# A change to a kernel

A Trainium2 kernel in Tile. Each change is traced through the code before it is run; then its result is given, and at the end why.

## The kernel

This version passes the check below.

~~~python
from contextlib import ExitStack
import concourse.bass as bass
import concourse.tile as tile
from concourse import mybir
from concourse.masks import make_identity
from concourse._compat import with_exitstack
F32 = mybir.dt.float32
I32 = mybir.dt.int32
AF = mybir.ActivationFunctionType
ALU = mybir.AluOpType
AX = mybir.AxisListType
P = 128
@with_exitstack
def kernel_body(
    ctx: ExitStack,
    tc: tile.TileContext,
    xT: bass.AP,
    ids0: bass.AP,
    ids1: bass.AP,
    a0: bass.AP,
    b0: bass.AP,
    w: bass.AP,
    wr: bass.AP,
    a1: bass.AP,
    b1: bass.AP,
    outT: bass.AP,
):
    nc = tc.nc
    D, NT = xT.shape
    O = outT.shape[0]
    NC = D // P
    NO = O // P
    E = wr.shape[2]
    R = P // E
    NB = ids1.shape[1]
    SEQ = NT // NB
    TB = 512
    NBLK = NT // TB
    NSUP = NBLK // 2
    BPB = TB // SEQ
    RANK = P // BPB
    NJ = TB // P
    HC = NC // 2
    HO = O // 2
    CG = 32
    NG = P // CG
    GT = TB // NG
    LANG_BIAS = 5.0
    SCALING = 2.0
    const = ctx.enter_context(tc.tile_pool(name="const", bufs=1))
    xpool = ctx.enter_context(tc.tile_pool(name="x", bufs=4))
    gpool = ctx.enter_context(tc.tile_pool(name="gather", bufs=2))
    one = ctx.enter_context(tc.tile_pool(name="one", bufs=1))
    small = ctx.enter_context(tc.tile_pool(name="small", bufs=2))
    hpool = ctx.enter_context(tc.tile_pool(name="hg", bufs=2))
    opool = ctx.enter_context(tc.tile_pool(name="o", bufs=2))
    ps_l = ctx.enter_context(tc.tile_pool(name="ps_l", bufs=4, space=bass.MemoryType.PSUM))
    ps_a = ctx.enter_context(tc.tile_pool(name="ps_a", bufs=2, space=bass.MemoryType.PSUM))
    ps_b = ctx.enter_context(tc.tile_pool(name="ps_b", bufs=2, space=bass.MemoryType.PSUM))
    ids_sb = const.tile([P, NBLK], I32, name="ids_sb")
    nc.sync.dma_start(ids_sb, ids0)
    pcol = const.tile([P, 1], I32, name="pcol")
    nc.gpsimd.iota(pcol, pattern=[[0, 1]], base=0, channel_multiplier=1)
    rcol_i = const.tile([P, 1], I32, name="rcol_i")
    nc.vector.tensor_scalar(rcol_i, pcol, RANK - 1, None, ALU.bitwise_and)
    rcol = const.tile([P, 1], F32, name="rcol")
    nc.vector.tensor_copy(rcol, rcol_i)
    idx = const.tile([P, NBLK], I32, name="idx")
    nc.vector.tensor_scalar(idx, ids_sb, float(RANK), rcol, ALU.mult, ALU.add)
    ga_t, gb_t, x_t = {}, {}, {}
    def gather(k):
        gb_t[k] = one.tile([P, D], F32, tag="gb", name=f"gb_{k}")
        nc.gpsimd.indirect_dma_start(
            out=gb_t[k],
            out_offset=None,
            in_=b0,
            in_offset=bass.IndirectOffsetOnAxis(ap=idx[:, k : k + 1], axis=0),
        )
        ga_t[k] = gpool.tile([P, D], F32, tag="ga", name=f"ga_{k}")
        nc.gpsimd.indirect_dma_start(
            out=ga_t[k],
            out_offset=None,
            in_=a0,
            in_offset=bass.IndirectOffsetOnAxis(ap=idx[:, k : k + 1], axis=0),
        )
    def load(k):
        x_t[k] = xpool.tile([P, NC, TB], F32, tag="x", name=f"x_{k}")
        h = NC // 2
        for i in range(2):
            nc.sync.dma_start(
                x_t[k][:, i * h : (i + 1) * h, :],
                xT[i * h * P : (i + 1) * h * P, k * TB : (k + 1) * TB].rearrange(
                    "(c p) t -> p c t", p=P
                ),
            )
    gather(0)
    load(0)
    gather(1)
    ids1_sb = const.tile([E, NB], I32, name="ids1_sb")
    nc.sync.dma_start(ids1_sb, ids1)
    wr_c = const.tile([P, NC, E], F32, name="wr_c")
    nc.sync.dma_start(wr_c, wr)
    a1_sb = const.tile([P, NC, P], F32, name="a1_sb")
    nc.sync.dma_start(a1_sb, a1)
    load(1)
    a_q = {}
    b1_sb = const.tile([P, O], F32, name="b1_sb")
    for i, j in ((1, 0), (1, 1), (0, 0), (0, 1)):
        a_q[i, j] = const.tile([P, HC, HO], F32, name=f"w_{i}{j}")
        nc.sync.dma_start(
            a_q[i, j], w[:, j * HC : (j + 1) * HC, i * HO : (i + 1) * HO]
        )
    nc.sync.dma_start(b1_sb, b1)
    ident = const.tile([P, P], F32, name="ident")
    make_identity(nc, ident)
    half_i = const.tile([P, 1], I32, name="half_i")
    nc.vector.tensor_scalar(half_i, pcol, RANK, None, ALU.bitwise_and)
    half = const.tile([P, 1], F32, name="half")
    nc.vector.tensor_copy(half, half_i)
    mask = const.tile([P, GT], F32, name="mask")
    nc.gpsimd.memset(mask[:, :SEQ], 0.0)
    nc.gpsimd.memset(mask[:, SEQ:], float(RANK))
    nc.vector.tensor_scalar(mask, mask, half, None, ALU.is_equal)
    wr_sb = const.tile([P, NC, CG], F32, name="wr_sb")
    nc.gpsimd.memset(wr_sb, 0.0)
    nc.gpsimd.tensor_copy(wr_sb[:, :, :E], wr_c)
    sel = const.tile([P, E], F32, name="sel")
    nc.gpsimd.memset(sel, 0.0)
    for gi in range(NG):
        nc.gpsimd.tensor_copy(
            sel[gi * CG : gi * CG + E, :], ident[gi * CG : gi * CG + E, gi * CG : gi * CG + E]
        )
    order_i = const.tile([P, NJ, E], I32, name="order_i")
    nc.gpsimd.iota(order_i, pattern=[[0, NJ], [-1, E]], base=E, channel_multiplier=0)
    order = const.tile([P, NJ, E], F32, name="order")
    nc.vector.tensor_copy(order, order_i)
    ecol = const.tile([E, 1], F32, name="ecol")
    nc.vector.tensor_copy(ecol, pcol[:E, :])
    lang = const.tile([E, NB], F32, name="lang")
    nc.vector.tensor_copy(lang, ids1_sb)
    bias = const.tile([P, NB], F32, name="bias")
    nc.gpsimd.memset(bias, 0.0)
    nc.vector.tensor_scalar(bias[:E, :], lang, ecol, LANG_BIAS, ALU.is_equal, ALU.mult)
    s_q = {n: const.tile([P, HC, HO], F32, name=f"s_{n}") for n in (1, 2, 4)}
    def weight_sums():
        for c in range(HC):
            nc.vector.tensor_tensor(s_q[1][:, c], a_q[1, 0][:, c], a_q[1, 1][:, c], ALU.add)
            nc.vector.tensor_tensor(a_q[1, 0][:, c], a_q[0, 0][:, c], a_q[1, 0][:, c], ALU.subtract)
            nc.vector.tensor_tensor(s_q[2][:, c], s_q[1][:, c], a_q[0, 0][:, c], ALU.subtract)
            nc.vector.tensor_tensor(s_q[4][:, c], a_q[0, 1][:, c], s_q[2][:, c], ALU.subtract)
        s_q[3] = a_q[1, 0]
    def first_of_max(logits, k, n):
        m = small.tile([P, NJ], F32, tag=f"m{n}", name=f"m{n}_{k}")
        nc.vector.tensor_reduce(m, logits, AX.X, ALU.max)
        c = small.tile([P, NJ, E], F32, tag=f"c{n}", name=f"c{n}_{k}")
        nc.vector.tensor_tensor(
            c, logits, m.unsqueeze(2).to_broadcast([P, NJ, E]), ALU.is_equal
        )
        nc.vector.tensor_tensor(c, c, order, ALU.mult)
        f = small.tile([P, NJ], F32, tag=f"f{n}", name=f"f{n}_{k}")
        nc.vector.tensor_reduce(f, c, AX.X, ALU.max)
        s = small.tile([P, NJ, E], F32, tag=f"s{n}", name=f"s{n}_{k}")
        nc.vector.tensor_tensor(s, c, f.unsqueeze(2).to_broadcast([P, NJ, E]), ALU.is_equal)
        return m, s
    def gates(k, lt):
        pl = ps_l.tile([P, NJ, E], F32, tag="l", name=f"pl_{k}")
        for j in range(NJ):
            nc.tensor.matmul(
                pl[:, j, :], lt[:, j * P : (j + 1) * P], sel, start=True, stop=True
            )
        l1 = small.tile([P, NJ, E], F32, tag="l1", name=f"l1_{k}")
        nc.vector.tensor_copy(l1, pl)
        m1, s1 = first_of_max(l1, k, 1)
        l2 = small.tile([P, NJ, E], F32, tag="l2", name=f"l2_{k}")
        nc.vector.scalar_tensor_tensor(l2, s1, -3.0e38, l1, ALU.mult, ALU.add)
        m2, s2 = first_of_max(l2, k, 2)
        d = small.tile([P, NJ], F32, tag="d", name=f"d_{k}")
        nc.vector.tensor_tensor(d, m2, m1, ALU.subtract)
        ex = small.tile([P, NJ], F32, tag="ex", name=f"ex_{k}")
        nc.scalar.activation(ex, d, AF.Exp)
        den = small.tile([P, NJ], F32, tag="den", name=f"den_{k}")
        nc.vector.tensor_scalar(den, ex, 1.0, None, ALU.add)
        w1 = small.tile([P, NJ], F32, tag="w1", name=f"w1_{k}")
        nc.vector.reciprocal(w1, den)
        nc.vector.tensor_scalar(w1, w1, SCALING, None, ALU.mult)
        w2 = small.tile([P, NJ], F32, tag="w2", name=f"w2_{k}")
        nc.vector.tensor_tensor(w2, ex, w1, ALU.mult)
        nc.vector.tensor_tensor(s1, s1, w1.unsqueeze(2).to_broadcast([P, NJ, E]), ALU.mult)
        nc.vector.tensor_tensor(s2, s2, w2.unsqueeze(2).to_broadcast([P, NJ, E]), ALU.mult)
        nc.vector.tensor_tensor(s1, s1, s2, ALU.add)
        g = one.tile([P, NJ * E, R], F32, tag="g", name=f"g_{k}")
        nc.vector.tensor_copy(
            g,
            s1.rearrange("p j e -> p (j e)").unsqueeze(2).to_broadcast([P, NJ * E, R]),
        )
        return g.rearrange("p (j e) r -> p j (e r)", j=NJ)
    hg_t, dhg_t = {}, {}
    def low_rank(k):
        st = {}
        per = TB // P
        def turn(g):
            def piece():
                if g == 0:
                    st["bt"] = one.tile([P, NC, P], F32, tag="bt", name=f"bt_{k}")
                pt = ps_l.tile([P, per, P], F32, tag="l", name=f"pt_{k}_{g}")
                for c in range(per):
                    cc = g * per + c
                    nc.tensor.transpose(pt[:, c, :], gb_t[k][:, cc * P : (cc + 1) * P], ident)
                nc.scalar.copy(st["bt"][:, g * per : (g + 1) * per, :], pt)
            return piece
        def project():
            pb = ps_l.tile([P, GT], F32, tag="l", name=f"pb_{k}")
            for c in range(NC):
                for gi in range(NG):
                    strip = slice(gi * CG, (gi + 1) * CG)
                    nc.tensor.matmul(
                        pb[strip, :],
                        st["bt"][:, c, strip],
                        x_t[k][:, c, gi * GT : (gi + 1) * GT],
                        start=(c == 0),
                        stop=(c == NC - 1),
                        tile_position=(0, gi * CG),
                    )
            st["bx"] = one.tile([P, GT], F32, tag="bx", name=f"bx_{k}")
            nc.vector.tensor_tensor(st["bx"], pb, mask, ALU.mult)
        def adapt(c0, n):
            def piece():
                px = [
                    ps_l.tile([P, n, GT], F32, tag="l", name=f"px_{k}_{c0}_{gi}")
                    for gi in range(NG)
                ]
                for c in range(n):
                    cc = c0 + c
                    for gi in range(NG):
                        strip = slice(gi * CG, (gi + 1) * CG)
                        nc.tensor.matmul(
                            px[gi][:, c, :],
                            ga_t[k][strip, cc * P : (cc + 1) * P],
                            st["bx"][strip, :],
                            start=True,
                            stop=True,
                            tile_position=(gi * CG, 0),
                        )
                for gi in range(NG):
                    xs = x_t[k][:, c0 : c0 + n, gi * GT : (gi + 1) * GT]
                    nc.vector.tensor_tensor(xs, px[gi], xs, ALU.add)
            return piece
        def route():
            plt = ps_l.tile([P, TB], F32, tag="l", name=f"plt_{k}")
            for c in range(NC):
                gi = c % NG
                nc.tensor.matmul(
                    plt[gi * CG : (gi + 1) * CG, :],
                    wr_sb[:, c, :],
                    x_t[k][:, c, :],
                    start=(c < NG),
                    stop=(c >= NC - NG),
                    tile_position=(0, gi * CG),
                )
            st["lt"] = one.tile([P, TB], F32, tag="lt", name=f"lt_{k}")
            nc.vector.tensor_tensor(
                st["lt"].rearrange("e (b s) -> e b s", b=BPB),
                plt.rearrange("e (b s) -> e b s", b=BPB),
                bias[:, k * BPB : (k + 1) * BPB].unsqueeze(2).to_broadcast([P, BPB, SEQ]),
                ALU.add,
            )
        def experts():
            ph = ps_l.tile([P, TB], F32, tag="l", name=f"ph_{k}")
            for c in range(NC):
                nc.tensor.matmul(
                    ph, a1_sb[:, c, :], x_t[k][:, c, :], start=(c == 0), stop=(c == NC - 1)
                )
            st["h"] = one.tile([P, TB], F32, tag="h", name=f"h_{k}")
            nc.scalar.copy(st["h"], ph)
        def gate():
            st["g"] = gates(k, st["lt"])
        def weigh():
            pg = ps_l.tile([P, NJ, P], F32, tag="l", name=f"pg_{k}")
            for j in range(NJ):
                nc.tensor.transpose(pg[:, j, :], st["g"][:, j, :], ident)
            hg_t[k] = hpool.tile([P, TB], F32, tag=f"hg{k % 2}", name=f"hg_{k}")
            nc.vector.tensor_tensor(
                hg_t[k], pg.rearrange("p j t -> p (j t)"), st["h"], ALU.mult
            )
            if k % 2 == 1:
                dhg_t[k // 2] = hpool.tile([P, TB], F32, tag="dhg", name=f"dhg_{k}")
                nc.vector.tensor_tensor(dhg_t[k // 2], hg_t[k - 1], hg_t[k], ALU.subtract)
        return (
            [turn(g) for g in range(NC // per)]
            + [project]
            + [adapt(c, per) for c in range(0, NC, per)]
            + [route, experts, gate, weigh]
        )
    def low_rank_pair(s):
        p0, p1 = low_rank(2 * s), low_rank(2 * s + 1)
        return (
            p0[:4] + p1[:2] + [p0[4], p1[2], p0[5], p1[3], p0[6], p0[7], p1[4]]
            + [p1[5], p1[6], p0[8], p1[7], p1[8]]
        )
    t_q = {n: one.tile([P, HC, TB], F32, name=f"t_{n}") for n in (2, 3, 4)}
    def token_sums(s):
        xa, xb = x_t[2 * s], x_t[2 * s + 1]
        t_q[1] = xb[:, :HC]
        for n, u, v in (
            (3, xb[:, HC:], xb[:, :HC]),
            (1, xb[:, :HC], xa[:, :HC]),
            (2, xb[:, HC:], t_q[1]),
            (4, xa[:, HC:], t_q[2]),
        ):
            for c in range(HC):
                nc.vector.tensor_tensor(t_q[n][:, c], u[:, c], v[:, c], ALU.subtract)
    def products(s, pieces):
        ka, kb = 2 * s, 2 * s + 1
        xa, xb = x_t[ka], x_t[kb]
        todo = list(pieces)
        n_slots = NO // 2 * 7
        done = [0, 0]
        def filler():
            done[0] += 1
            while done[1] < len(todo) * done[0] // n_slots:
                todo[done[1]]()
                done[1] += 1
        def product(ps, sw, tx, i, start, last=None):
            n = HC + (last is not None)
            for c in range(HC):
                nc.tensor.matmul(
                    ps,
                    sw[:, c, i * P : (i + 1) * P],
                    tx[:, c, :],
                    start=(start and c == 0),
                    stop=(c == n - 1),
                    skip_group_check=True,
                )
            if last is not None:
                o, hx = last
                nc.tensor.matmul(
                    ps, b1_sb[:, o * P : (o + 1) * P], hx, start=False, stop=True,
                    skip_group_check=True,
                )
            filler()
        def store(t, o, k):
            nc.sync.dma_start(outT[o * P : (o + 1) * P, k * TB : (k + 1) * TB], t)
        def out_tile(n, i):
            pool = opool if n < 3 else one
            return pool.tile([P, TB], F32, tag=f"o{n}", name=f"o{n}_{s}_{i}")
        for i0 in range(0, NO // 2, 2):
            pair = (i0, i0 + 1)
            a, b, u1, u2 = {}, {}, {}, {}
            for i in pair:
                a[i] = ps_a.tile([P, TB], F32, tag="a", name=f"pa_{s}_{i}")
                product(a[i], a_q[0, 0], xa[:, :HC], i, True)
                u1[i] = out_tile(1, i)
                nc.vector.tensor_tensor(u1[i], a[i], xa[:, i], ALU.add)
                c = ps_b.tile([P, TB], F32, tag="b", name=f"pc_{s}_{i}")
                product(c, a_q[0, 1], xa[:, HC:], i, True, (i, hg_t[ka]))
                nc.vector.tensor_tensor(u1[i], c, u1[i], ALU.add)
                store(u1[i], i, ka)
            for i in pair:
                product(a[i], s_q[2], t_q[2], i, False)
                u2[i] = out_tile(2, i)
                nc.vector.tensor_tensor(u2[i], a[i], xa[:, HC + i], ALU.add)
            for i in pair:
                b[i] = ps_b.tile([P, TB], F32, tag="b", name=f"pb_{s}_{i}")
                product(b[i], s_q[3], t_q[3], i, True, (NO // 2 + i, hg_t[kb]))
            for i in pair:
                product(a[i], s_q[1], t_q[1], i, False)
                u4 = out_tile(4, i)
                nc.vector.tensor_tensor(u4, a[i], xb[:, HC + i], ALU.add)
                nc.vector.tensor_tensor(u4, b[i], u4, ALU.add)
                store(u4, NO // 2 + i, kb)
            for i in pair:
                product(a[i], s_q[4], xb[:, HC:], i, False, (i, hg_t[kb]))
                u3 = out_tile(3, i)
                nc.vector.tensor_tensor(u3, a[i], t_q[1][:, i], ALU.add)
                nc.vector.tensor_tensor(u3, u3, xa[:, i], ALU.add)
                store(u3, i, kb)
            for i in pair:
                product(b[i], a_q[1, 1], t_q[4], i, False, (NO // 2 + i, dhg_t[s]))
                nc.vector.tensor_tensor(u2[i], b[i], u2[i], ALU.add)
                store(u2[i], NO // 2 + i, ka)
    first = low_rank_pair(0)
    for n, piece in enumerate(first):
        piece()
        if n == len(first) // 2:
            weight_sums()
    for s in range(NSUP):
        token_sums(s)
        pieces = []
        if s + 1 < NSUP:
            for k in (2 * s + 2, 2 * s + 3):
                gather(k)
                load(k)
            pieces = low_rank_pair(s + 1)
        products(s, pieces)
def kernel(x, itok_B_4_50, itok_B_0_7, L0_cond_A, L0_cond_B, L1_cond_W, L1_cond_Wr, L1_cond_A, L1_cond_B):
    import numpy as np
    import concourse.bacc as bacc
    from concourse.bass_utils import run_bass_kernel_spmd
    NB, SEQ, D = x.shape
    NT = NB * SEQ
    NA, _, RANK = L0_cond_A.shape
    O = L1_cond_W.shape[0]
    E, R, _ = L1_cond_A.shape
    NC = D // P
    BPB = 512 // SEQ
    NBLK = NB // BPB
    def d_major(a):
        return a.reshape(a.shape[0], NC, P).transpose(2, 1, 0)
    laid = {
        "xT": np.asarray(x).reshape(NT, D).transpose(1, 0),
        "ids0": np.broadcast_to(
            np.asarray(itok_B_4_50).reshape(NBLK, BPB).transpose(1, 0).reshape(BPB, 1, NBLK),
            (BPB, RANK, NBLK),
        ).reshape(P, NBLK),
        "ids1": np.broadcast_to(np.asarray(itok_B_0_7).reshape(1, NB), (E, NB)),
        "a0": np.asarray(L0_cond_A).transpose(0, 2, 1).reshape(NA * RANK, D),
        "b0": np.asarray(L0_cond_B).reshape(NA * RANK, D),
        "w": d_major(np.asarray(L1_cond_W)),
        "wr": d_major(np.asarray(L1_cond_Wr)),
        "a1": d_major(np.asarray(L1_cond_A).reshape(E * R, D)),
        "b1": np.asarray(L1_cond_B).transpose(0, 2, 1).reshape(E * R, O),
    }
    nc = bacc.Bacc("TRN2", target_bir_lowering=False, num_devices=1)
    arrays, args = {}, []
    for name, a in laid.items():
        a = np.ascontiguousarray(a)
        arrays[f"in_{name}"] = a
        args.append(
            nc.dram_tensor(f"in_{name}", a.shape, mybir.dt.from_np(a.dtype), kind="ExternalInput").ap()
        )
    args.append(nc.dram_tensor("out_T", (O, NT), F32, kind="ExternalOutput").ap())
    with tile.TileContext(nc) as tc:
        kernel_body(tc, *args)
    r = run_bass_kernel_spmd(nc, [arrays], core_ids=[0])
    return np.ascontiguousarray(r.results[0]["out_T"].transpose(1, 0)).reshape(NB, SEQ, O)
~~~

## The check

Each version is built for the chip and then run in the instruction-level simulator with its race detector on. The run must end, and the outputs must be finite and agree with the reference within bounds. A version can fail by a data race, a semaphore race, a deadlock, NaN or inf, wrong values, a read of memory that it has not written, or a refusal by the build. The simulator fills memory that was never written with NaN and refuses most reads of bytes that still belong to an earlier tile. Tile gives a tile its slot at its first write; tiles of one tag take their slots in the order in which the code first writes them, while other ready work may be reordered; a deadlock over slots is found when the kernel is built.

## Change 1, to the kernel above

~~~diff
--- before.py
+++ after.py
@@ -68,8 +68,9 @@
     idx = const.tile([P, NBLK], I32, name="idx")
     nc.vector.tensor_scalar(idx, ids_sb, float(RANK), rcol, ALU.mult, ALU.add)
     ga_t, gb_t, x_t = {}, {}, {}
+    pin = tc.keep_in_program_order
     def gather(k):
-        gb_t[k] = one.tile([P, D], F32, tag="gb", name=f"gb_{k}")
+        gb_t[k] = gpool.tile([P, D], F32, tag="gb", name=f"gb_{k}")
         nc.gpsimd.indirect_dma_start(
             out=gb_t[k],
             out_offset=None,
@@ -96,13 +97,14 @@
     gather(0)
     load(0)
     gather(1)
+    load(1)
     ids1_sb = const.tile([E, NB], I32, name="ids1_sb")
     nc.sync.dma_start(ids1_sb, ids1)
-    wr_c = const.tile([P, NC, E], F32, name="wr_c")
-    nc.sync.dma_start(wr_c, wr)
+    wr_sb = const.tile([P, NC, CG], F32, name="wr_sb")
+    nc.gpsimd.memset(wr_sb, 0.0)
+    nc.sync.dma_start(wr_sb[:, :, :E], wr)
     a1_sb = const.tile([P, NC, P], F32, name="a1_sb")
     nc.sync.dma_start(a1_sb, a1)
-    load(1)
     a_q = {}
     b1_sb = const.tile([P, O], F32, name="b1_sb")
     for i, j in ((1, 0), (1, 1), (0, 0), (0, 1)):
@@ -121,9 +123,6 @@
     nc.gpsimd.memset(mask[:, :SEQ], 0.0)
     nc.gpsimd.memset(mask[:, SEQ:], float(RANK))
     nc.vector.tensor_scalar(mask, mask, half, None, ALU.is_equal)
-    wr_sb = const.tile([P, NC, CG], F32, name="wr_sb")
-    nc.gpsimd.memset(wr_sb, 0.0)
-    nc.gpsimd.tensor_copy(wr_sb[:, :, :E], wr_c)
     sel = const.tile([P, E], F32, name="sel")
     nc.gpsimd.memset(sel, 0.0)
     for gi in range(NG):
@@ -165,9 +164,9 @@
     def gates(k, lt):
         pl = ps_l.tile([P, NJ, E], F32, tag="l", name=f"pl_{k}")
         for j in range(NJ):
-            nc.tensor.matmul(
+            pin(nc.tensor.matmul(
                 pl[:, j, :], lt[:, j * P : (j + 1) * P], sel, start=True, stop=True
-            )
+            ))
         l1 = small.tile([P, NJ, E], F32, tag="l1", name=f"l1_{k}")
         nc.vector.tensor_copy(l1, pl)
         m1, s1 = first_of_max(l1, k, 1)
@@ -205,7 +204,7 @@
                 pt = ps_l.tile([P, per, P], F32, tag="l", name=f"pt_{k}_{g}")
                 for c in range(per):
                     cc = g * per + c
-                    nc.tensor.transpose(pt[:, c, :], gb_t[k][:, cc * P : (cc + 1) * P], ident)
+                    pin(nc.tensor.transpose(pt[:, c, :], gb_t[k][:, cc * P : (cc + 1) * P], ident))
                 nc.scalar.copy(st["bt"][:, g * per : (g + 1) * per, :], pt)
             return piece
         def project():
@@ -213,14 +212,14 @@
             for c in range(NC):
                 for gi in range(NG):
                     strip = slice(gi * CG, (gi + 1) * CG)
-                    nc.tensor.matmul(
+                    pin(nc.tensor.matmul(
                         pb[strip, :],
                         st["bt"][:, c, strip],
                         x_t[k][:, c, gi * GT : (gi + 1) * GT],
                         start=(c == 0),
                         stop=(c == NC - 1),
                         tile_position=(0, gi * CG),
-                    )
+                    ))
             st["bx"] = one.tile([P, GT], F32, tag="bx", name=f"bx_{k}")
             nc.vector.tensor_tensor(st["bx"], pb, mask, ALU.mult)
         def adapt(c0, n):
@@ -233,14 +232,14 @@
                     cc = c0 + c
                     for gi in range(NG):
                         strip = slice(gi * CG, (gi + 1) * CG)
-                        nc.tensor.matmul(
+                        pin(nc.tensor.matmul(
                             px[gi][:, c, :],
                             ga_t[k][strip, cc * P : (cc + 1) * P],
                             st["bx"][strip, :],
                             start=True,
                             stop=True,
                             tile_position=(gi * CG, 0),
-                        )
+                        ))
                 for gi in range(NG):
                     xs = x_t[k][:, c0 : c0 + n, gi * GT : (gi + 1) * GT]
                     nc.vector.tensor_tensor(xs, px[gi], xs, ALU.add)
@@ -249,14 +248,14 @@
             plt = ps_l.tile([P, TB], F32, tag="l", name=f"plt_{k}")
             for c in range(NC):
                 gi = c % NG
-                nc.tensor.matmul(
+                pin(nc.tensor.matmul(
                     plt[gi * CG : (gi + 1) * CG, :],
                     wr_sb[:, c, :],
                     x_t[k][:, c, :],
                     start=(c < NG),
                     stop=(c >= NC - NG),
                     tile_position=(0, gi * CG),
-                )
+                ))
             st["lt"] = one.tile([P, TB], F32, tag="lt", name=f"lt_{k}")
             nc.vector.tensor_tensor(
                 st["lt"].rearrange("e (b s) -> e b s", b=BPB),
@@ -267,9 +266,9 @@
         def experts():
             ph = ps_l.tile([P, TB], F32, tag="l", name=f"ph_{k}")
             for c in range(NC):
-                nc.tensor.matmul(
+                pin(nc.tensor.matmul(
                     ph, a1_sb[:, c, :], x_t[k][:, c, :], start=(c == 0), stop=(c == NC - 1)
-                )
+                ))
             st["h"] = one.tile([P, TB], F32, tag="h", name=f"h_{k}")
             nc.scalar.copy(st["h"], ph)
         def gate():
@@ -277,7 +276,7 @@
         def weigh():
             pg = ps_l.tile([P, NJ, P], F32, tag="l", name=f"pg_{k}")
             for j in range(NJ):
-                nc.tensor.transpose(pg[:, j, :], st["g"][:, j, :], ident)
+                pin(nc.tensor.transpose(pg[:, j, :], st["g"][:, j, :], ident))
             hg_t[k] = hpool.tile([P, TB], F32, tag=f"hg{k % 2}", name=f"hg_{k}")
             nc.vector.tensor_tensor(
                 hg_t[k], pg.rearrange("p j t -> p (j t)"), st["h"], ALU.mult
@@ -323,20 +322,20 @@
         def product(ps, sw, tx, i, start, last=None):
             n = HC + (last is not None)
             for c in range(HC):
-                nc.tensor.matmul(
+                pin(nc.tensor.matmul(
                     ps,
                     sw[:, c, i * P : (i + 1) * P],
                     tx[:, c, :],
                     start=(start and c == 0),
                     stop=(c == n - 1),
                     skip_group_check=True,
-                )
+                ))
             if last is not None:
                 o, hx = last
-                nc.tensor.matmul(
+                pin(nc.tensor.matmul(
                     ps, b1_sb[:, o * P : (o + 1) * P], hx, start=False, stop=True,
                     skip_group_check=True,
-                )
+                ))
             filler()
         def store(t, o, k):
             nc.sync.dma_start(outT[o * P : (o + 1) * P, k * TB : (k + 1) * TB], t)
@@ -378,11 +377,12 @@
                 product(b[i], a_q[1, 1], t_q[4], i, False, (NO // 2 + i, dhg_t[s]))
                 nc.vector.tensor_tensor(u2[i], b[i], u2[i], ALU.add)
                 store(u2[i], NO // 2 + i, ka)
-    first = low_rank_pair(0)
-    for n, piece in enumerate(first):
+    p0, p1 = low_rank(0), low_rank(1)
+    for piece in p0[:4] + p1[:2] + [p0[4], p1[2], p0[5], p1[3], p0[6], p1[4], p0[7], p1[5], p1[6]]:
         piece()
-        if n == len(first) // 2:
-            weight_sums()
+    weight_sums()
+    for piece in [p0[8], p1[7]]:
+        piece()
     for s in range(NSUP):
         token_sums(s)
         pieces = []
@@ -391,6 +391,10 @@
                 gather(k)
                 load(k)
             pieces = low_rank_pair(s + 1)
+        else:
+            pieces = []
+        if s == 0:
+            pieces = [p1[8]] + pieces
         products(s, pieces)
 def kernel(x, itok_B_4_50, itok_B_0_7, L0_cond_A, L0_cond_B, L1_cond_W, L1_cond_Wr, L1_cond_A, L1_cond_B):
     import numpy as np
~~~

### Trace

1. The diff, in order.
 - `pin = tc.keep_in_program_order`: a name for an ordering call on PE instructions.
 - `gb_t[k]` goes from `one` (1 slot) to `gpool` (2 slots), tag `gb`.
 - `load(1)` moves ahead of the ids1, wr and a1 loads.
 - `wr_c` goes; `wr_sb` is memset on gpsimd, then a sync DMA writes `[:, :, :E]`.
 - The old `wr_sb` memset and copy go.
 - `pin(...)` wraps the matmuls and transposes in `gates`, `turn`, `project`, `adapt`, `route`, `experts`, `weigh` and `product`.
 - The first pair is listed by hand, `weight_sums()` moves later, and `p1[8]` moves into `products(0)`.
 - The `else: pieces = []` repeats a default.

2. Sizes. Indices `p0[0]` to `p0[8]` cover a low-rank list, so NC//4 + 1 + NC//4 + 4 = 9 and NC = 8, D = 1024. The residual adds and quadrant products give O = 1024, NO = 8, HC = 4. `GT` = 128 is the mask width, with two sequences per group, so SEQ = 64, BPB = 8, RANK = 16. E = 8 and R = 16 fit E*R = 128. NB is not printed.

3. Does SBUF still hold it? The move adds 4096 bytes, so the total is formed, with small tiles padded to 32 bytes and NB = 32.
 - const: five index columns 160, ids1 128, wr_sb 1024, a1 4096, w 4×8192 = 32768, b1 4096, ident 512, half 64, mask 512, sel 32, order 256, ecol 32, lang and bias 256, s_q 24576. Sum 68512.
 - x: 4×16384 = 65536. gather: 2×4096 for ga plus 2×4096 for gb = 16384.
 - one: bt 4096, bx 512, lt, h and g 6144, t_q 24576, o3 and o4 4096. Sum 39424.
 - small: 1056×2 = 2112. hg: 3×2×2048 = 12288. o: 2×2×2048 = 8192.
 The total is 212448 against about 208 KiB (the Trainium skill's SBUF page: 224 KiB less 16 KiB of descriptor scratch). The margin is 544 bytes at most. NB = 64 adds 384 and still fits at 212832. Retaining the 256 bytes of `wr_c` would exceed the limit only in that larger case. It fits, thinly.

4. `gb` slots. gb_0 and gb_1 take the two slots with no wait. gb_2 needs gb_0 released by the transposes of `p0[:2]`, and gb_3 needs the transposes of `p1[:2]`; both are earlier in the code. The gpsimd gathers no longer wait for transposes that need `ident`, which gpsimd builds later.

5. Who fills `wr_sb`? `nc.gpsimd.memset(wr_sb, 0.0)` writes all 32 columns, then the DMA writes columns 0 to 7 from `wr`, shape [128, 8, 8], the same shape as the destination slice. Both are F32, so there is no cast and the sync queue is legal. The overlap is write after write on one tile, and Tile orders it with a semaphore. Columns 8 to 31 stay zero, so every PSUM row of `route` is written with finite values.

6. Does `load(1)` want a busy slot? Tag `x` has four slots and this is the second tile. No.

7. Can the pinned PE order form a cycle over slots? The risk is a tile whose first write comes before the last read of the tile it replaces. The first list runs: turn0, turn0, project0, adapt0a, turn1, turn1, adapt0b, project1, route0, adapt1a, experts0, adapt1b, gate0, route1, experts1.
 - bt_1 is written in the fifth piece; bt_0 is last read in project0, the third. Fine.
 - bx_1 is written in project1, after adapt0b. Fine.
 - lt_1 is written in route1, after gate0 reads lt_0. Fine.
 - h_1 is copied in experts1, but h_0 is last read in `p0[8]`, which comes later, and `one` has one slot. Is this a deadlock?

8. The h case. The matmuls of experts1 write ph_1 in a `ps_l` slot and do not need h. Only `nc.scalar.copy(st["h"], ph)` waits. Next on PE are the pg_0 transposes. They need g_0, already produced from gate0, and one `l` slot; ph_1 holds one of four, and earlier tiles drain. VectorE then multiplies pg_0 by h_0, h_0 is released, and the copy proceeds. `weight_sums()` between them is VectorE work on loaded weights and needs neither h nor PE. No cycle.

9. `adapt` takes four `l` tiles at once. Are four obtainable under pinned order? Before adapt1b the open tiles are at most ph_0 and px of adapt1a; their readers are VectorE adds and the copy to the free h_0. All can finish. No adapt sits between experts1 and weigh0, where ph_1 is held. In later pairs the order is experts1, weigh0 again.

10. g: g_1 is written in `p1[7]`, after `p0[8]` read g_0. g_2 comes in the next pair, after `p1[8]`, which heads `todo`. h_2 likewise waits for h_1's read in `p1[8]`, earlier in the code.

11. Is `hg_t[1]` set before its first use? With NSUP above 1, `todo` has 1 + 18 = 19 entries and `n_slots` = 4*7 = 28. Filler 1 gives 19//28 = 0; filler 2 gives 38//28 = 1, so `p1[8]` runs after the second product. Products 1 to 4 use `hg_t[ka]` at most; 5 and 6 use s_q[2]. `hg_t[kb]` is first read by product 7, and `dhg_t[0]` after that. A middle trip, filler 14, gives 9 pieces; filler 28 gives 19, so `hg_t[3]` exists before `products(1)`. With NSUP = 1 the single piece would wait for filler 28 and the lookup would fail, but the super-block code (four x slots, reloads under `s + 1 < NSUP`) points to more. NT is not printed.

12. Does delaying `p1[8]` read changed data? `token_sums(0)` overwrites x_t[1][:, :4] in place, but weigh reads only g, h, ident and hg_t[0]. route1 and experts1 read x_t[1] earlier. `dhg` is hg_0 - hg_1, both unchanged.

13. `weight_sums()` overwrites a_q[1,0] after s_q[1] has read it, and all of it precedes `products`. Only the position moved. In `products` the ps_a and ps_b groups keep their own banks, so a transpose with `start` semantics in `ps_l` clears none of their written bits; it goes to a different bank, per the Trainium skill's PSUM page.

14. `pin` takes each returned instruction and its result is unused. Its definition is not printed; an ordering constraint in program order on PE alters no operand, and steps 7 to 10 find no cycle.

15. Weighing. The riskiest new access is product 7's read of `hg_t[1]`, closed by 19*2//28 = 1. The h slot closes because weigh0's PE work needs nothing from the waiting copy. The space margin of a few hundred bytes is the main residual doubt, then NT. The forecast is a pass.

Verdict before the run: it passes the check (chance of passing: 82 in 100).

### Result

The version passed the check. It also gave the right result on a Trainium2 chip.

## Why change 1 passed

A near version deadlocked:

~~~text
DeadlockException: Deadlock detected!
Tile ga_2_535 (needed by I-538, InstDMACopy from kernel.py::81) is waiting for a slot of tag 'ga' of pool 'gather' (bufs=2); all of that tag's slots are held by ga_0_99, ga_1_110.
Tile gb_4_1120 (needed by I-1123, InstDMACopy from kernel.py::74) is waiting for a slot of tag 'gb' of pool 'gather' (bufs=2); all of that tag's slots are held by gb_2_531, gb_3_542.
Tile bx_1_288 (needed by I-289, InstTensorTensor from kernel.py::224) is waiting for a slot of tag 'bx' of pool 'one' (bufs=1); all of that tag's slots are held by bx_0_216.
[cut]
~~~

From that version to this one:

~~~diff
--- before.py
+++ after.py
@@ -379,5 +379,5 @@
                 store(u2[i], NO // 2 + i, ka)
     p0, p1 = low_rank(0), low_rank(1)
-    for piece in p0[:4] + p1[:3] + [p0[4], p1[3], p0[5], p0[6], p1[4], p0[7], p1[5], p1[6]]:
+    for piece in p0[:4] + p1[:2] + [p0[4], p1[2], p0[5], p1[3], p0[6], p1[4], p0[7], p1[5], p1[6]]:
         piece()
     weight_sums()
~~~

The easiest place to break is the order of the first pair's pieces. `bx` comes from pool `one` and has one slot. In `project`, `bx_1` is written from `pb_1`, a tile of the four-slot tag `l` in `ps_l`. Each `adapt` piece reads `bx` and needs four `l` tiles (`px`) at once, because its matmuls run over all `gi` before any `px` is read.

The passing list has `[p0[4], p1[2], ...]`. The second adapt of block 0, the last reader of `bx_0`, comes before the project of block 1, so `bx_0` can be released.

The near version had `p1[:3]` before `p0[4]`. The pinned project of block 1 filled `pb_1` first. Its `bx_1` write then waited for `bx_0`, while `p0[4]` needed four `l` slots with one held by `pb_1`. The message names the first half: `bx_1_288` waits for the slot of `bx_0_216`. The `l` half is likely, since the printed part does not name it. The waits of `ga_2` and `gb_4` are likely consequences. The rule is that a slot frees only after the last use of its tile, while PE, where pinned, keeps code order; it comes from the code and the message.

The single slots of `lt` and `g` hold by the same kind of order. That of `h` does not: the copy into `h_1` comes before `weigh` of block 0 reads `h_0`, and it is safe because that `weigh` needs only one `l` slot while `ph_1` holds one of four.

The trace in hindsight. The forecast was right. Step 7 decided it with "bx_1 is written in project1, after adapt0b", the very order the near version reversed. It did not say that `pb_1` would also hold one of the four `l` slots that `adapt` needs. Step 15 ranked the read of `hg_t[1]` as riskiest, a different place, though its count 19*2//28 = 1 is right.

Step 3 assumed "NB = 32", which is false if the near version ran the same shapes. The message names `gb_4`, so NSUP is at least 3, NBLK at least 6 and NB at least 48. The total is then at least 212640, and its "margin is 544 bytes" is at most about 200. The result settles that the tiles fit, and `gb_4` settles the NSUP doubt of step 11. E = 8 in step 2 and the behaviour of `pin` in step 14 rested on unprinted lines.

To carry over. When pieces of two blocks are interleaved with PE pinned to code order, list each single-slot tile's last read against its successor's first write, and count the PSUM slots that a waiting successor's source still holds against those the last reader needs.
